# A change to a kernel

A Trainium2 kernel in raw Bass. Each change is traced through the code before it is run; then its result is given, and at the end why.

## The inputs

From the reference program:

~~~python
kernel_name = 'mk_adj_preln_d4_adj_r2_e38b14'
~~~

The reference program's inputs, by name, type and shape:

~~~text
x: float32 [64, 128, 384]
adj: float32 [64, 128, 128]
L0_gnn_Wq: float32 [384, 384]
L0_gnn_Wk: float32 [384, 384]
L0_gnn_Wv: float32 [384, 384]
L0_gnn_bv: float32 [384]
L0_gnn_Wo: float32 [384, 384]
L0_gnn_bo: float32 [384]
L1_gnn_W_left: float32 [384, 384]
L1_gnn_b_left: float32 [384]
L1_gnn_W_self: float32 [384, 384]
L1_gnn_b_self: float32 [384]
L1_gnn_W_right: float32 [384, 384]
L1_gnn_b_right: float32 [384]
L1_gnn_gamma: float32 [384]
L1_gnn_beta: float32 [384]
L2_gnn_Wl: float32 [2, 384, 384]
L2_gnn_bl: float32 [2, 384]
L2_gnn_Ws: float32 [2, 384, 384]
L2_gnn_bs: float32 [2, 384]
L2_gnn_Wr: float32 [2, 384, 384]
L2_gnn_br: float32 [2, 384]
L2_gnn_ln_w: float32 [2, 384]
L2_gnn_ln_b: float32 [2, 384]
L3_gnn_Wq: float32 [384, 384]
L3_gnn_Wk: float32 [384, 384]
L3_gnn_Wv: float32 [384, 384]
L3_gnn_bv: float32 [384]
L3_gnn_Wo: float32 [384, 384]
L3_gnn_bo: float32 [384]
~~~

## The kernel

This version passes the check below. Parts that the changes do not touch are left out, as marked.

~~~python
from contextlib import ExitStack
import concourse.bass as bass
from concourse import mybir
F32 = mybir.dt.float32
F32R = mybir.dt.float32r
ALU = mybir.AluOpType
ACT = mybir.ActivationFunctionType
AX = mybir.AxisListType
GRAPHS, NODES, FEATURES, HEADS = 64, 128, 384, 12
HEAD = FEATURES // HEADS
CHUNKS = FEATURES // 128
PER_CHUNK = HEADS // CHUNKS
GROUP = 4
GROUPS = GRAPHS // GROUP
SCORES = HEADS
BANKS_PER_GROUP = GROUP * CHUNKS
SCALE = float(FEATURES) ** -0.5
EPS_IN, EPS_OUT, EPS_SUM = 1e-5, 1e-12, 1e-10
BIAS_TIMES = {"attention0": 2.0, "attention3": 1.0}
PASSES = ("attention0", "convolution1", "convolution2a", "convolution2b", "attention3")
WEIGHTS, VECTORS = 4, 5
def build(nc, x_in, adj_in, consts_in, weights_in, vectors_in, out):
    x1 = nc.dram_tensor("x_after_0", [GRAPHS, NODES, FEATURES], F32, kind="Internal").ap()
    x2 = nc.dram_tensor("x_after_1", [GRAPHS, NODES, FEATURES], F32, kind="Internal").ap()
    h2 = nc.dram_tensor("h_inside_2", [GRAPHS, NODES, FEATURES], F32, kind="Internal").ap()
    x3 = nc.dram_tensor("x_after_2", [GRAPHS, NODES, FEATURES], F32, kind="Internal").ap()
    source = (x_in, x1, x2, h2, x3)
    residual = (x_in, x1, None, x2, x3)
    target = (x1, x2, h2, x3, out)
    with ExitStack() as ctx:
        def sb(name, shape, dtype=F32):
            return ctx.enter_context(nc.sbuf_tensor(name, shape, dtype))
        def sem(name):
            return ctx.enter_context(nc.semaphore(name))
# ... lines 35 to 42 left out
        vectors = sb("vectors", [128, 2, VECTORS, FEATURES])
# ... lines 44 to 46 left out
        ys = sb("ys", [128, GROUP, FEATURES])
# ... lines 48 to 71 left out
        left, right, own, normed = (scratch[:, k * FEATURES:(k + 1) * FEATURES] for k in range(4))
# ... lines 73 to 91 left out
        bank = [ctx.enter_context(nc.psum_tensor(f"bank{i}", [128, 512], F32)) for i in range(8)]
# ... lines 93 to 99 left out
        pass_done = sem("pass_done")
        weights_rounded, weights_split = sem("weights_rounded"), sem("weights_split")
        x_loaded, h_made = sem("x_loaded"), sem("h_made")
# ... lines 103 to 116 left out
        c_h_loaded = [sem(f"c_h_loaded{b}") for b in range(GROUP)]
        c_adj_loaded = [sem(f"c_adj_loaded{b}") for b in range(GROUP)]
        c_res_loaded = [sem(f"c_res_loaded{b}") for b in range(GROUP)]
        c_y_stored = [sem(f"c_y_stored{b}") for b in range(GROUP)]
        gT_made, gT_kept, gT_rounded = sem("gT_made"), sem("gT_kept"), sem("gT_rounded")
        gT_split, u_made = sem("gT_split"), sem("u_made")
        left_made, left_kept = sem("left_made"), sem("left_kept")
        right_made, right_kept = sem("right_made"), sem("right_kept")
        own_made, own_copied, own_kept = sem("own_made"), sem("own_copied"), sem("own_kept")
# ... lines 126 to 132 left out
        o_normed, o_scaled, o_shifted, c_y_kept = (
            sem("o_normed"), sem("o_scaled"), sem("o_shifted"), sem("c_y_kept"))
        matrices = [len(ms) for ms in weights_in]
        def loads_of_weight(p, w):
            return 16 * sum(1 for count in matrices[:p + 1] if w < count)
        def splits_of_weight(p, w):
            return sum(matrices[:p]) + w + 1
        def flat(ap):
            return ap.rearrange("p a b -> p (a b)")
        def vector(p, v):
            return vectors[:, p % 2, v, :]
        def finish_pass(eng, p):
            eng.drain().then_inc(pass_done, 1)
            eng.wait_ge(pass_done, 5 * (p + 1))
        def first_group(p):
            return GROUPS if PASSES[p] == "attention3" else 0 if p == 0 else GROUPS * (p - 1)
        def is_attention(p):
            return PASSES[p].startswith("attention")
        def normalises(p):
            return PASSES[p] != "convolution2b"
        def normalised(p, n):
            return n - first_group(p) + GROUPS * sum(1 for q in range(p) if normalises(q))
        def next_normalised(p, n, last):
            if not last:
                return normalised(p, n + 1) if normalises(p) else None
            more = p + 1 < len(PASSES) and normalises(p + 1)
            return normalised(p + 1, first_group(p + 1)) if more else None
        def groups_of(eng, p, body):
            n0 = first_group(p)
            body(n0, 0, True, False)
            with eng.Fori(1, GROUPS - 1) as i:
                body(i + n0, i, False, False)
            body(n0 + GROUPS - 1, GROUPS - 1, False, True)
        block = ctx.enter_context(nc.Block())
        @block.sync
        def _(sp):
            def graphs(dram, i):
                return dram[bass.ts(i, GROUP)].rearrange("b n d -> n b d")
            def graph(dram, i, b):
                return dram[bass.ds(i * GROUP + b, 1)].rearrange("b n d -> (b n) d")
            def load_weight(p, w):
                sp.dma_start(weights[:, w], weights_in[p][w].rearrange("(c k) n -> k c n", k=128)
                             ).then_inc(weight_loaded[w], 16)
            def load_vectors(p):
                for v, vec in enumerate(vectors_in[p]):
                    sp.dma_start(vector(p, v), vec.partition_broadcast(128)).then_inc(vectors_loaded[p], 16)
            def load_next_params(p):
                if p + 1 < len(PASSES):
                    sp.wait_ge(weights_split, sum(matrices[:p + 1]))
                    for w in range(matrices[p + 1]):
                        load_weight(p + 1, w)
                    load_vectors(p + 1)
            def wait_stored(p, groups):
                stored = a_y_stored if is_attention(p) else c_y_stored
                for s in stored:
                    sp.wait_ge(s, 16 * (first_group(p) + groups))
# ... lines 189 to 194 left out
            def load_adj(i):
                sp.dma_start(adj[:], graphs(adj_in, i)).then_inc(a_adj_loaded, 16)
            def load_adj_of_graph(i, b):
                sp.dma_start(adj[:, b], graph(adj_in, i, b)).then_inc(c_adj_loaded[b], 16)
            def attention(p):
# ... lines 200 to 203 left out
                def store(n, i, half):
                    sp.wait_ge(a_y_kept, GROUP * n + 2 * half + 2)
                    sp.dma_start(pairs[half, :, i], ys[:, 2 * half:2 * half + 2]).then_inc(a_y_stored[half], 16)
                def body(n, i, first, last):
                    if next_normalised(p, n, last) is not None:
                        sp.wait_ge(x_held, 2 * n + 2)
                        load_x(p, i, last)
                    if not first:
                        store(n - 1, i - 1, 1)
                    if not last or p + 1 < len(PASSES):
                        sp.wait_ge(scores_kept, BANKS_PER_GROUP * n + BANKS_PER_GROUP)
                    if not last:
                        load_adj(i + 1)
                    elif p + 1 < len(PASSES):
                        for b in range(GROUP):
                            load_adj_of_graph(0, b)
                    store(n, i, 0)
                    if last:
                        store(n, i, 1)
                groups_of(sp, p, body)
            def convolution(p):
                if residual[p] is not None:
                    for b in range(GROUP):
                        sp.dma_start(res[:, b], graph(residual[p], 0, b)).then_inc(c_res_loaded[b], 16)
                load_next_params(p)
                wait_stored(p - 1, GROUPS)
                def store(i, b, count, more):
                    sp.wait_ge(c_y_kept, count)
                    sp.dma_start(graph(target[p], i, b), ys[:, b]).then_inc(c_y_stored[b], 16)
                    if more and residual[p] is not None:
                        sp.dma_start(res[:, b], graph(residual[p], i + 1, b)).then_inc(c_res_loaded[b], 16)
                def body(n, i, first, last):
                    following = next_normalised(p, n, last)
                    if following is not None:
                        sp.wait_ge(h_made, GROUP * following)
                        load_x(p, i, last)
                    for b in range(GROUP):
                        sp.wait_ge(e_adj_done, GROUP * n + b + 1)
                        if not last:
                            load_adj_of_graph(i + 1, b)
                        elif not is_attention(p + 1):
                            load_adj_of_graph(0, b)
                        elif b == GROUP - 1:
                            load_adj(0)
                        if not last and not normalises(p):
                            sp.wait_ge(gT_made, GROUP * n + b + 1)
                            sp.dma_start(hs[:, b], graph(source[p], i + 1, b)).then_inc(c_h_loaded[b], 16)
                        if last and not normalises(p + 1):
                            sp.wait_ge(gT_made, GROUP * n + b + 1)
                            sp.wait_ge(c_y_stored[b], 16 * (first_group(p) + 1))
                            sp.dma_start(hs[:, b], graph(source[p + 1], 0, b)).then_inc(c_h_loaded[b], 16)
                        if b > 0:
                            store(i, b - 1, GROUP * n + b, not last)
                        elif not first:
                            store(i - 1, GROUP - 1, GROUP * n, True)
                    if last:
                        store(i, GROUP - 1, GROUP * n + GROUP, False)
                groups_of(sp, p, body)
            sp.dma_start(xs[:], graphs(x_in, 0)).then_inc(x_loaded, 16)
            sp.dma_start(consts[:], consts_in).then_inc(consts_loaded, 16)
            for w in range(matrices[0]):
                load_weight(0, w)
                if w == 1:
                    load_adj(0)
            load_vectors(0)
            for p in range(len(PASSES)):
                (attention if is_attention(p) else convolution)(p)
                finish_pass(sp, p)
            wait_stored(len(PASSES) - 1, GROUPS)
        @block.tensor
        def _(pe):
            def product(to, left_high, left_low, right_high, right_low, c):
                pe.matmul(to, left_high, right_high, start=c == 0, stop=False)
                pe.matmul(to, left_high, right_low, start=False, stop=False)
                return pe.matmul(to, left_low, right_high, start=False, stop=c == CHUNKS - 1)
            def attention(p):
                WQ, WK, WV, WO = range(4)
                def transpose_h(n, c, first):
                    if c == 0:
                        pe.wait_ge(h_made, GROUP * normalised(p, n) + GROUP)
                    if c < 2 and not first:
                        pe.wait_ge(v_kept, GROUP * n - GROUP + 3 + c)
# ... lines 286 to 445 left out
            def convolution(p):
                WL, WR, WS = range(3)
                def project(n, b, w, to, kept, made, first):
                    if first and b == 0:
                        pe.wait_ge(weights_split, splits_of_weight(p, w))
                    pe.wait_ge(gT_split, GROUP * n + b + 1)
                    pe.wait_ge(kept, GROUP * n + b)
                    for c in range(CHUNKS):
                        mm = product(to[:, 0:FEATURES], gT_high[:, b % 2, c], gT_low[:, b % 2, c],
                                     weights_high[:, w, c], weights_low[:, w, c], c)
                    mm.then_inc(made, 1)
                def transpose_attn(n, b):
                    pe.wait_ge(attn_done, GROUP * n + b + 1)
                    pe.wait_ge(attnT_kept, GROUP * n + b)
                    pe.transpose(attnT_bank[:, 0:128], attn[:], ident).then_inc(attnT_made, 1)
                def transpose_g(n, b):
                    if normalises(p):
                        pe.wait_ge(h_made, GROUP * normalised(p, n) + b + 1)
                    else:
                        pe.wait_ge(c_h_loaded[b], 16 * (n - first_group(p)) + 16)
                    pe.wait_ge(gT_rounded, GROUP * n + b)
                    for c in range(CHUNKS):
                        mm = pe.transpose(gT_bank[:, c * 128:(c + 1) * 128], hs[:, b, c * 128:(c + 1) * 128], ident)
                    mm.then_inc(gT_made, 1)
                def gram(n, b):
                    pe.wait_ge(gT_kept, GROUP * n + b + 1)
                    pe.wait_ge(u_exp_done, GROUP * n + b)
                    for c in range(CHUNKS):
                        mm = pe.matmul(u_bank[:, 0:128], gT[:, b % 2, c], gT[:, b % 2, c],
                                       start=c == 0, stop=c == CHUNKS - 1)
                    mm.then_inc(u_made, 1)
                def mix(n, b):
                    pe.wait_ge(mix_kept, GROUP * n + b)
                    pe.wait_ge(attnT_kept, GROUP * n + b + 1)
                    pe.wait_ge(left_kept, GROUP * n + b + 1)
                    pe.matmul(mix_bank[:, 0:FEATURES], attn_leftT[:], left[:], start=True, stop=False)
                    pe.wait_ge(right_kept, GROUP * n + b + 1)
                    pe.matmul(mix_bank[:, 0:FEATURES], attn_rightT[:], right[:], start=False, stop=True
                              ).then_inc(mix_made, 1)
                def body(n, i, first, last):
                    for b in range(GROUP):
                        more = not (last and b == GROUP - 1)
                        n1, b1 = (n, b + 1) if b + 1 < GROUP else (n + 1, 0)
                        project(n, b, WL, left_bank, left_kept, left_made, first)
                        transpose_attn(n, b)
                        if more:
                            transpose_g(n1, b1)
                        project(n, b, WR, right_bank, right_kept, right_made, first)
                        if more:
                            gram(n1, b1)
                        project(n, b, WS, own_bank, own_copied, own_made, first)
                        mix(n, b)
                n0 = first_group(p)
                transpose_g(n0, 0)
                gram(n0, 0)
                groups_of(pe, p, body)
            pe.wait_ge(consts_loaded, 16)
            for p in range(len(PASSES)):
                (attention if is_attention(p) else convolution)(p)
                finish_pass(pe, p)
        @block.scalar
        def _(act):
            def normalise(number, b):
                if b == 0:
                    act.wait_ge(rstd_done, number + 1)
                act.activation(hs[:, b], xs[:, b], ACT.Relu, bias=shift[:, b:b + 1],
                               scale=rstd[:, b:b + 1]).then_inc(h_made, 1)
            def round_weight(p, w):
                act.wait_ge(weight_loaded[w], loads_of_weight(p, w))
                act.copy(flat(weights_high[:, w]), flat(weights[:, w])).then_inc(weights_rounded, 1)
            def attention(p):
                def round_hT(n, c):
                    act.wait_ge(hT_made, CHUNKS * n + c + 1)
                    act.copy(flat(hT_high[:, c]), proj_bank[c % 2][:, :]).then_inc(hT_rounded, 1)
                def keep_q(n, m):
                    act.wait_ge(q_made, CHUNKS * n + m + 1)
                    act.mul(flat(qT[:, m]), proj_bank[(m + 1) % 2][:, :], SCALE).then_inc(q_kept, 1)
# ... lines 523 to 528 left out
                def exponentials(n, b):
                    act.wait_ge(max_taken, GROUP * n + b + 1)
                    act.activation(probs[:, b], probs[:, b], ACT.Exp).then_inc(exp_done, 1)
                def keep_probsT(n, b, m):
                    t = CHUNKS * b + m
                    act.wait_ge(probsT_made, BANKS_PER_GROUP * n + t + 1)
                    act.copy(flat(probsT[:, m]), probsT_bank[t % 2][:, :]).then_inc(probsT_kept, 1)
                def round_headsT(n, b):
                    act.wait_ge(headsT_made, GROUP * n + b + 1)
                    act.copy(flat(headsT_high[:, b % 2]), headsT_bank[:, 0:FEATURES]).then_inc(headsT_rounded, 1)
# ... lines 539 to 543 left out
                def keep_all_probsT(n, b):
                    for m in range(CHUNKS):
                        keep_probsT(n, b, m)
                def body(n, i, first, last):
                    following = next_normalised(p, n, last)
                    if not first:
                        keep_all_probsT(n - 1, 2)
                    hold_x(n)
                    if not first:
                        round_headsT(n - 1, 2)
                    if not first:
                        keep_probsT(n - 1, 3, 0)
                        keep_probsT(n - 1, 3, 1)
                    exponentials(n, 0)
                    if not first:
                        keep_probsT(n - 1, 3, 2)
                    if not first:
                        round_headsT(n - 1, 3)
                    exponentials(n, 1)
                    keep_all_probsT(n, 0)
                    if following is not None:
                        normalise(following, 0)
                    round_headsT(n, 0)
                    keep_probsT(n, 1, 0)
                    keep_probsT(n, 1, 1)
                    if following is not None:
                        for b in (1, 2, 3):
                            normalise(following, b)
                    keep_probsT(n, 1, 2)
                    if not last:
                        for c in range(CHUNKS):
                            round_hT(n + 1, c)
                        round_headsT(n, 1)
                        keep_q(n + 1, 0)
                        exponentials(n, 2)
                        keep_q(n + 1, 1)
                        keep_q(n + 1, 2)
                        exponentials(n, 3)
                        keep_k(n + 1, 0)
                        keep_k(n + 1, 1)
                        keep_k(n + 1, 2)
                    else:
                        exponentials(n, 2)
                        round_headsT(n, 1)
                        exponentials(n, 3)
                        keep_all_probsT(n, 2)
                        round_headsT(n, 2)
                        keep_all_probsT(n, 3)
                        round_headsT(n, 3)
# ... lines 593 to 606 left out
            def convolution(p):
                def keep_gT(n, b):
                    act.wait_ge(gT_made, GROUP * n + b + 1)
                    act.copy(flat(gT[:, b % 2]), gT_bank[:, 0:FEATURES]).then_inc(gT_kept, 1)
                    act.copy(flat(gT_high[:, b % 2]), gT_bank[:, 0:FEATURES]).then_inc(gT_rounded, 1)
                def copy_own(n, b):
                    act.wait_ge(own_made, GROUP * n + b + 1)
                    act.wait_ge(mix_kept, GROUP * n + b)
                    act.copy(own[:], own_bank[:, 0:FEATURES]).then_inc(own_copied, 1)
                def exponentials(n, b):
                    act.wait_ge(u_max_found, GROUP * n + b + 1)
                    act.mul(neg_max_scaled[:], neg_max[:], SCALE).then_inc(u_max_scaled, 1)
                    act.wait_ge(u_max_scaled, GROUP * n + b + 1)
                    act.activation(e[:], u_bank[:, 0:128], ACT.Exp, bias=neg_max_scaled[:], scale=SCALE,
                                   accum_out=e_sum[:]).then_inc(u_exp_done, 1)
                def normalise_out(count, b):
                    act.wait_ge(o_rstd_done, count)
                    act.activation(normed[:], mixed[:, b % 2], ACT.Identity, bias=o_shift[:, b % 2:b % 2 + 1],
                                   scale=o_rstd[:, b % 2:b % 2 + 1]).then_inc(o_normed, 1)
                def body(n, i, first, last):
                    following = next_normalised(p, n, last)
                    for b in range(GROUP):
                        more = not (last and b == GROUP - 1)
                        n1, b1 = (n, b + 1) if b + 1 < GROUP else (n + 1, 0)
                        if more:
                            keep_gT(n1, b1)
                        if b > 0 or not first:
                            normalise_out(GROUP * n + b, (b - 1) % GROUP)
                        if more:
                            exponentials(n1, b1)
                        copy_own(n, b)
                        if b == 2 and following is not None:
                            for b2 in range(GROUP):
                                normalise(following, b2)
                    if last:
                        normalise_out(GROUP * n + GROUP, GROUP - 1)
                n0 = first_group(p)
                round_weight(p, 0)
                keep_gT(n0, 0)
                round_weight(p, 1)
                exponentials(n0, 0)
                round_weight(p, 2)
                groups_of(act, p, body)
            for b in range(GROUP):
                normalise(0, b)
            for p in range(len(PASSES)):
                (attention if is_attention(p) else convolution)(p)
                finish_pass(act, p)
        @block.gpsimd
        def _(pool):
            def reciprocal_deviation(n):
                pool.wait_ge(var_done, n + 1)
                pool.tensor_tensor(rstd[:], var_eps[:], minus_half[:], ALU.pow).then_inc(pow_done, 1)
                pool.wait_ge(pow_done, n + 1)
                pool.tensor_tensor(shift[:], neg_mean[:], rstd[:], ALU.mult).then_inc(rstd_done, 1)
            def attention(p):
                BV, BO = range(2)
                pool.wait_ge(vectors_loaded[p], 16 * len(vectors_in[p]))
                def keep_residual(n, b, first):
                    if not first:
                        pool.wait_ge(a_y_kept, GROUP * (n - 1) + b + 1)
                    if b < 2:
                        pool.wait_ge(x_loaded, 16 * normalised(p, n) + 16)
                        x_of = xs[:, b]
                    else:
# ... lines 672 to 684 left out
                def body(n, i, first, last):
                    for b in (0, 1):
                        keep_residual(n, b, first)
                    if not first:
                        normalise_probs(n - 1, 3)
                    take_max(n, 0)
                    take_max(n, 1)
                    normalise_probs(n, 0)
                    normalise_probs(n, 1)
                    following = next_normalised(p, n, last)
                    if following is not None:
                        reciprocal_deviation(following)
                    for b in (2, 3):
                        keep_residual(n, b, first)
                    take_max(n, 2)
                    take_max(n, 3)
                    normalise_probs(n, 2)
                    if last:
                        normalise_probs(n, 3)
                groups_of(pool, p, body)
            def convolution(p):
                BL, BR, BS, GAMMA, BETA = range(5)
                def add_own_bias(n, b):
                    pool.wait_ge(own_copied, GROUP * n + b + 1)
                    pool.tensor_tensor(own[:], own[:], vector(p, BS), ALU.add).then_inc(own_kept, 1)
                def split_gT(n, b):
                    pool.wait_ge(gT_rounded, GROUP * n + b + 1)
                    pool.tensor_tensor(flat(gT_low[:, b % 2]), flat(gT[:, b % 2]), flat(gT_high[:, b % 2]).bitcast(F32),
                                       ALU.subtract).then_inc(gT_split, 1)
                def out_deviation(count, b):
                    pool.wait_ge(o_var, count)
                    pool.tensor_tensor(o_rstd[:, b % 2:b % 2 + 1], o_var_eps[:], minus_half[:, 0:1], ALU.pow
                                       ).then_inc(o_pow, 1)
                    pool.wait_ge(o_pow, count)
                    pool.tensor_tensor(o_shift[:, b % 2:b % 2 + 1], o_neg_mean[:], o_rstd[:, b % 2:b % 2 + 1],
                                       ALU.mult).then_inc(o_rstd_done, 1)
                def scale_and_shift(count):
                    pool.wait_ge(o_normed, count)
                    pool.tensor_tensor(normed[:], normed[:], vector(p, GAMMA), ALU.mult).then_inc(o_scaled, 1)
                    pool.wait_ge(o_scaled, count)
                    pool.tensor_tensor(normed[:], normed[:], vector(p, BETA), ALU.add).then_inc(o_shifted, 1)
                def body(n, i, first, last):
                    following = next_normalised(p, n, last)
                    for b in range(GROUP):
                        n1, b1 = (n, b + 1) if b + 1 < GROUP else (n + 1, 0)
                        if b > 0 or not first:
                            out_deviation(GROUP * n + b, (b - 1) % GROUP)
                        if not (last and b == GROUP - 1):
                            split_gT(n1, b1)
                        if b > 0 or not first:
                            scale_and_shift(GROUP * n + b)
                        add_own_bias(n, b)
                        if b == 1 and following is not None:
                            reciprocal_deviation(following)
                    if last:
                        out_deviation(GROUP * n + GROUP, GROUP - 1)
                        scale_and_shift(GROUP * n + GROUP)
                split_gT(first_group(p), 0)
                pool.wait_ge(vectors_loaded[p], 16 * len(vectors_in[p]))
                groups_of(pool, p, body)
            pool.memset(minus_half[:], -0.5)
            pool.memset(kT[:], 0.0).then_inc(keys_zeroed, 1)
            pool.wait_ge(keys_zeroed, 1)
            reciprocal_deviation(0)
# ... lines 749 to 753 left out
        def _(dve):
            def wait_in_memset(sem_, value):
                dve.wait_ge(sem_, value)
                dve.memset(spare[:], 0.0)
            def split_weight(p, w):
                dve.wait_ge(weight_loaded[w], loads_of_weight(p, w))
                dve.wait_ge(weights_rounded, splits_of_weight(p, w))
                dve.tensor_tensor(flat(weights_low[:, w]), flat(weights[:, w]), flat(weights_high[:, w]).bitcast(F32),
                                  ALU.subtract).then_inc(weights_split, 1)
            def wait_stored_before(p, b):
                if is_attention(p) and p > 0:
                    dve.wait_ge(c_y_stored[b], 16 * (first_group(p - 1) + GROUPS))
                elif not is_attention(p) and is_attention(p - 1):
                    dve.wait_ge(a_y_stored[b // 2], 16 * (first_group(p - 1) + GROUPS))
            def moments_of(n):
                dve.wait_ge(x_loaded, 16 * n + 16)
                for b in range(GROUP):
                    ins = dve.bn_stats(stats[:, b], xs[:, b])
                ins.then_inc(bn_done, 1)
                wait_in_memset(bn_done, n + 1)
                for b in range(GROUP):
                    ins = dve.bn_aggr(moments[:, b], stats[:, b])
                ins.then_inc(mv_done, 1)
                dve.wait_ge(mv_done, n + 1)
                dve.tensor_scalar(neg_mean[:], moments[:, :, 0], -1.0, None, ALU.mult)
                dve.tensor_scalar(var_eps[:], moments[:, :, 1], EPS_IN, None, ALU.add).then_inc(var_done, 1)
            def attention(p):
                BV, BO = range(2)
                n0 = first_group(p)
                def split_hT(n, c):
                    dve.wait_ge(hT_rounded, CHUNKS * n + c + 1)
                    dve.tensor_tensor(flat(hT_low[:, c]), proj_bank[c % 2][:, :], flat(hT_high[:, c]).bitcast(F32),
                                      ALU.subtract).then_inc(hT_kept, 1)
# ... lines 787 to 793 left out
                def split_headsT(n, b):
                    dve.wait_ge(headsT_rounded, GROUP * n + b + 1)
                    dve.tensor_tensor(flat(headsT_low[:, b % 2]), headsT_bank[:, 0:FEATURES],
                                      flat(headsT_high[:, b % 2]).bitcast(F32), ALU.subtract).then_inc(headsT_kept, 1)
# ... lines 798 to 813 left out
                def find_max(n, b):
                    dve.wait_ge(scores_kept, BANKS_PER_GROUP * n + CHUNKS * b + CHUNKS)
                    dve.tensor_reduce(row_max[:, b], probs[:, b], AX.X, ALU.max).then_inc(max_found, 1)
                def find_abs(n, b):
                    dve.tensor_reduce(row_abs[:, b], probs[:, b], AX.X, ALU.max, apply_absolute_value=True
                                      ).then_inc(abs_found, 1)
# ... lines 820 to 827 left out
                def keep_y(n, b):
                    dve.wait_ge(a_y_stored[b // 2], 16 * n)
                    dve.wait_ge(res_made, GROUP * n + b + 1)
                    dve.wait_ge(y_made, GROUP * n + b + 1)
                    dve.tensor_tensor(ys[:, b], y_bank[:, 0:FEATURES], res[:, b], ALU.add).then_inc(a_y_kept, 1)
                def body(n, i, first, last):
                    for m in range(CHUNKS):
                        add_bias(n, 0, m)
                    if not first:
                        invert_sums(n - 1, 3)
                    keep_v(n, 0)
                    find_max(n, 0)
                    find_abs(n, 0)
                    keep_v(n, 1)
                    if not first:
                        split_headsT(n - 1, 2)
                    for m in range(CHUNKS):
                        add_bias(n, 1, m)
                    find_max(n, 1)
                    find_abs(n, 1)
                    invert_sums(n, 0)
                    if not first:
                        keep_y(n - 1, 2)
                        split_headsT(n - 1, 3)
                    add_bias(n, 2, 0)
                    keep_v(n, 2)
                    add_bias(n, 2, 1)
                    keep_v(n, 3)
                    invert_sums(n, 1)
                    add_bias(n, 2, 2)
                    if not first:
                        keep_y(n - 1, 3)
                    following = next_normalised(p, n, last)
                    if following is not None:
                        moments_of(following)
                    add_bias(n, 3, 0)
                    split_headsT(n, 0)
                    add_bias(n, 3, 1)
                    find_max(n, 2)
                    add_bias(n, 3, 2)
                    find_abs(n, 2)
                    if not last:
                        split_hT(n + 1, 0)
                        split_hT(n + 1, 1)
                    keep_y(n, 0)
                    if not last:
                        split_hT(n + 1, 2)
                        split_headsT(n, 1)
                    find_max(n, 3)
                    if not last:
                        find_abs(n, 3)
                        keep_y(n, 1)
                        invert_sums(n, 2)
                        for m in range(CHUNKS):
                            keep_k(n + 1, m)
                    else:
                        find_abs(n, 3)
                        invert_sums(n, 2)
                        split_headsT(n, 1)
                        invert_sums(n, 3)
                        keep_y(n, 1)
                        split_headsT(n, 2)
                        keep_y(n, 2)
                        split_headsT(n, 3)
                        keep_y(n, 3)
# ... lines 893 to 895 left out
                for w in (1, 2, 3):
                    split_weight(p, w)
                dve.wait_ge(vectors_loaded[p], 16 * len(vectors_in[p]))
                if p == 0:
                    dve.wait_ge(keys_zeroed, 1)
# ... lines 901 to 903 left out
                for m in range(CHUNKS):
                    keep_k(n0, m)
                groups_of(dve, p, body)
            def convolution(p):
                BL, BR, BS, GAMMA, BETA = range(5)
                n0 = first_group(p)
                residuals = 0 if p == 1 else -GROUPS
                def keep_side(n, b, to, bank_, v, made, kept):
                    dve.wait_ge(made, GROUP * n + b + 1)
                    dve.tensor_tensor(to[:], bank_[:, 0:FEATURES], vector(p, v), ALU.add).then_inc(kept, 1)
                def split_attn(n, b):
                    dve.wait_ge(attnT_made, GROUP * n + b + 1)
                    dve.tensor_tensor(attn_leftT[:], attnT_bank[:, 0:128], later, ALU.mult)
                    dve.tensor_tensor(attn_rightT[:], attnT_bank[:, 0:128], earlier, ALU.mult).then_inc(attnT_kept, 1)
                def find_max(n, b):
                    dve.wait_ge(u_made, GROUP * n + b + 1)
                    dve.tensor_reduce(neg_max[:], u_bank[:, 0:128], AX.X, ALU.max, negate=True).then_inc(u_max_found, 1)
                def attention_rows(n, b):
                    dve.wait_ge(c_adj_loaded[b], 16 * n + 16)
                    dve.wait_ge(u_exp_done, GROUP * n + b + 1)
                    dve.tensor_tensor_reduce(out=e_adj[:], in0=e[:], in1=adj[:, b], scale=1.0, scalar=0.0,
                                             op0=ALU.mult, op1=ALU.add, accum_out=e_adj_sum[:]).then_inc(e_adj_done, 1)
                    dve.wait_ge(e_adj_done, GROUP * n + b + 1)
                    dve.scalar_tensor_tensor(out=denom[:], in0=e_sum[:], scalar=EPS_SUM, in1=e_adj_sum[:],
                                             op0=ALU.mult, op1=ALU.add).then_inc(denom_done, 1)
                    dve.wait_ge(denom_done, GROUP * n + b + 1)
                    dve.reciprocal(inv_denom[:], denom[:]).then_inc(denom_inverted, 1)
                    dve.wait_ge(denom_inverted, GROUP * n + b + 1)
                    dve.tensor_scalar(attn[:], e_adj[:], inv_denom[:], None, ALU.mult).then_inc(attn_done, 1)
                    dve.wait_ge(attn_done, GROUP * n + b + 1)
                    dve.tensor_tensor_reduce(out=attn_ident[:], in0=attn[:], in1=ident, scale=1.0, scalar=0.0,
                                             op0=ALU.mult, op1=ALU.add, accum_out=diag[:, b % 2:b % 2 + 1]
                                             ).then_inc(diag_done, 1)
                def mix_own(n, b):
                    dve.wait_ge(own_kept, GROUP * n + b + 1)
                    dve.wait_ge(diag_done, GROUP * n + b + 1)
                    dve.wait_ge(mix_made, GROUP * n + b + 1)
                    dve.scalar_tensor_tensor(out=mixed[:, b % 2], in0=own[:], scalar=diag[:, b % 2:b % 2 + 1],
                                             in1=mix_bank[:, 0:FEATURES], op0=ALU.mult, op1=ALU.add
                                             ).then_inc(mix_kept, 1)
                    dve.wait_ge(mix_kept, GROUP * n + b + 1)
                    dve.bn_stats(o_stats[:], mixed[:, b % 2]).then_inc(o_bn, 1)
                    wait_in_memset(o_bn, GROUP * n + b + 1)
                    dve.bn_aggr(o_moments[:], o_stats[:]).then_inc(o_mv, 1)
                    dve.wait_ge(o_mv, GROUP * n + b + 1)
                    dve.tensor_scalar(o_neg_mean[:], o_moments[:, 0:1], -1.0, None, ALU.mult)
                    dve.tensor_scalar(o_var_eps[:], o_moments[:, 1:2], EPS_OUT, None, ALU.add).then_inc(o_var, 1)
                def keep_y(n, b, count):
                    dve.wait_ge(c_y_stored[b], 16 * n)
                    if residual[p] is not None:
                        dve.wait_ge(c_res_loaded[b], 16 * (n + residuals) + 16)
                    dve.wait_ge(o_shifted, count)
                    if residual[p] is not None:
                        dve.scalar_tensor_tensor(out=ys[:, b], in0=normed[:], scalar=0.0, in1=res[:, b],
                                                 op0=ALU.max, op1=ALU.add).then_inc(c_y_kept, 1)
                    else:
                        dve.tensor_scalar(ys[:, b], normed[:], 0.0, None, ALU.max).then_inc(c_y_kept, 1)
                def body(n, i, first, last):
                    following = next_normalised(p, n, last)
                    for b in range(GROUP):
                        more = not (last and b == GROUP - 1)
                        n1, b1 = (n, b + 1) if b + 1 < GROUP else (n + 1, 0)
                        keep_side(n, b, left, left_bank, BL, left_made, left_kept)
                        split_attn(n, b)
                        keep_side(n, b, right, right_bank, BR, right_made, right_kept)
                        if b == 1 and following is not None:
                            moments_of(following)
                        if more:
                            find_max(n1, b1)
                            attention_rows(n1, b1)
                        if b > 0:
                            keep_y(n, b - 1, GROUP * n + b)
                        elif not first:
                            keep_y(n - 1, GROUP - 1, GROUP * n)
                        mix_own(n, b)
                    if last:
                        keep_y(n, GROUP - 1, GROUP * n + GROUP)
                split_weight(p, 0)
                find_max(n0, 0)
                split_weight(p, 1)
                split_weight(p, 2)
                attention_rows(n0, 0)
                dve.wait_ge(vectors_loaded[p], 16 * len(vectors_in[p]))
                for b in range(GROUP):
                    wait_stored_before(p, b)
                groups_of(dve, p, body)
            dve.wait_ge(consts_loaded, 16)
            moments_of(0)
# ... lines 992 to 994 left out
def kernel(x, adj, L0_gnn_Wq, L0_gnn_Wk, L0_gnn_Wv, L0_gnn_bv, L0_gnn_Wo, L0_gnn_bo, L1_gnn_W_left, L1_gnn_b_left,
# ... lines 996 to 1003 left out
    def give(name, a):
        arrays[name] = np.ascontiguousarray(a)
        return nc.dram_tensor(name, arrays[name].shape, mybir.dt.from_np(arrays[name].dtype),
                              kind="ExternalInput").ap()
# ... lines 1008 to 1016 left out
    vectors = (
        (L0_gnn_bv, L0_gnn_bo),
        (L1_gnn_b_left, L1_gnn_b_right, L1_gnn_b_self, L1_gnn_gamma, L1_gnn_beta),
        (L2_gnn_bl[0], L2_gnn_br[0], L2_gnn_bs[0], L2_gnn_ln_w[0], L2_gnn_ln_b[0]),
        (L2_gnn_bl[1], L2_gnn_br[1], L2_gnn_bs[1], L2_gnn_ln_w[1], L2_gnn_ln_b[1]),
        (L3_gnn_bv, L3_gnn_bo),
# ... lines 1023 to 1026 left out
    out = nc.dram_tensor("y_out", (GRAPHS, NODES, FEATURES), F32, kind="ExternalOutput").ap()
# ... lines 1028 to 1030 left out
~~~

## The check

Each version is built for the chip and then run in the instruction-level simulator with its race detector on. The run must end, and the outputs must be finite and agree with the reference within bounds. A version can fail by a data race, a semaphore race, a deadlock, NaN or inf, wrong values, a read of memory that it has not written, or a refusal by the build. The simulator fills memory that was never written with NaN and refuses most reads of bytes that still belong to an earlier tile. The race detector takes semaphore waits and drains, with what follows from them, as order. Queue order serves between TensorE's matmuls and transposes, except in the row-tile case below; on another engine it does not order a compute instruction's write after an earlier compute instruction's read, whatever the distance. It also counts as data races, when nothing orders them, two engines on one PSUM bank and 32-partition quadrant, reads included; two matmuls from different row tiles of one tiling mode into one bank and quadrant; and two Pool instructions in which different Q7 cores both read or both write the same 16 partitions, the cores being counted from each operand's start partition. A wait on an engine's compute instruction covers its earlier compute instructions. Most reads of SBUF or PSUM bytes last written under another tensor's name are refused, padding included.

## Change 1, to the kernel above

~~~diff
--- before.py
+++ after.py
@@ -141,9 +141,19 @@
             return ap.rearrange("p a b -> p (a b)")
         def vector(p, v):
             return vectors[:, p % 2, v, :]
+        def goes_on(p):
+            return 0 <= p < len(PASSES) - 1 and PASSES[p].startswith("convolution") and PASSES[p + 1].startswith("convolution")
         def finish_pass(eng, p):
-            eng.drain().then_inc(pass_done, 1)
-            eng.wait_ge(pass_done, 5 * (p + 1))
+            if not goes_on(p):
+                eng.drain().then_inc(pass_done, 1)
+                eng.wait_ge(pass_done, 5 * sum(1 for q in range(p + 1) if not goes_on(q)))
+        def after(p, n, b, last):
+            n1, b1 = (n, b + 1) if b + 1 < GROUP else (n + 1, 0)
+            ends = last and b == GROUP - 1
+            return not ends or goes_on(p), n1, b1, p + 1 if ends and goes_on(p) else p
+        def before(p, b, first):
+            starts = first and b == 0
+            return not starts or goes_on(p - 1), (b - 1) % GROUP, p - 1 if starts else p
         def first_group(p):
             return GROUPS if PASSES[p] == "attention3" else 0 if p == 0 else GROUPS * (p - 1)
         def is_attention(p):
@@ -226,10 +236,10 @@
                     for b in range(GROUP):
                         sp.dma_start(res[:, b], graph(residual[p], 0, b)).then_inc(c_res_loaded[b], 16)
                 load_next_params(p)
-                wait_stored(p - 1, GROUPS)
-                def store(i, b, count, more):
+                wait_stored(p - 1, GROUPS - 1 if goes_on(p - 1) else GROUPS)
+                def store(of, i, b, count, more):
                     sp.wait_ge(c_y_kept, count)
-                    sp.dma_start(graph(target[p], i, b), ys[:, b]).then_inc(c_y_stored[b], 16)
+                    sp.dma_start(graph(target[of], i, b), ys[:, b]).then_inc(c_y_stored[b], 16)
                     if more and residual[p] is not None:
                         sp.dma_start(res[:, b], graph(residual[p], i + 1, b)).then_inc(c_res_loaded[b], 16)
                 def body(n, i, first, last):
@@ -253,11 +263,14 @@
                             sp.wait_ge(c_y_stored[b], 16 * (first_group(p) + 1))
                             sp.dma_start(hs[:, b], graph(source[p + 1], 0, b)).then_inc(c_h_loaded[b], 16)
                         if b > 0:
-                            store(i, b - 1, GROUP * n + b, not last)
+                            store(p, i, b - 1, GROUP * n + b, not last)
                         elif not first:
-                            store(i - 1, GROUP - 1, GROUP * n, True)
-                    if last:
-                        store(i, GROUP - 1, GROUP * n + GROUP, False)
+                            store(p, i - 1, GROUP - 1, GROUP * n, True)
+                        elif goes_on(p - 1):
+                            store(p - 1, GROUPS - 1, GROUP - 1, GROUP * n, False)
+                            wait_stored(p - 1, GROUPS)
+                    if last and not goes_on(p):
+                        store(p, i, GROUP - 1, GROUP * n + GROUP, False)
                 groups_of(sp, p, body)
             sp.dma_start(xs[:], graphs(x_in, 0)).then_inc(x_loaded, 16)
             sp.dma_start(consts[:], consts_in).then_inc(consts_loaded, 16)
@@ -458,11 +471,11 @@
                     pe.wait_ge(attn_done, GROUP * n + b + 1)
                     pe.wait_ge(attnT_kept, GROUP * n + b)
                     pe.transpose(attnT_bank[:, 0:128], attn[:], ident).then_inc(attnT_made, 1)
-                def transpose_g(n, b):
-                    if normalises(p):
-                        pe.wait_ge(h_made, GROUP * normalised(p, n) + b + 1)
+                def transpose_g(of, n, b):
+                    if normalises(of):
+                        pe.wait_ge(h_made, GROUP * normalised(of, n) + b + 1)
                     else:
-                        pe.wait_ge(c_h_loaded[b], 16 * (n - first_group(p)) + 16)
+                        pe.wait_ge(c_h_loaded[b], 16 * (n - first_group(of)) + 16)
                     pe.wait_ge(gT_rounded, GROUP * n + b)
                     for c in range(CHUNKS):
                         mm = pe.transpose(gT_bank[:, c * 128:(c + 1) * 128], hs[:, b, c * 128:(c + 1) * 128], ident)
@@ -484,20 +497,20 @@
                               ).then_inc(mix_made, 1)
                 def body(n, i, first, last):
                     for b in range(GROUP):
-                        more = not (last and b == GROUP - 1)
-                        n1, b1 = (n, b + 1) if b + 1 < GROUP else (n + 1, 0)
+                        more, n1, b1, of = after(p, n, b, last)
                         project(n, b, WL, left_bank, left_kept, left_made, first)
                         transpose_attn(n, b)
                         if more:
-                            transpose_g(n1, b1)
+                            transpose_g(of, n1, b1)
                         project(n, b, WR, right_bank, right_kept, right_made, first)
                         if more:
                             gram(n1, b1)
                         project(n, b, WS, own_bank, own_copied, own_made, first)
                         mix(n, b)
                 n0 = first_group(p)
-                transpose_g(n0, 0)
-                gram(n0, 0)
+                if not goes_on(p - 1):
+                    transpose_g(p, n0, 0)
+                    gram(n0, 0)
                 groups_of(pe, p, body)
             pe.wait_ge(consts_loaded, 16)
             for p in range(len(PASSES)):
@@ -626,26 +639,36 @@
                 def body(n, i, first, last):
                     following = next_normalised(p, n, last)
                     for b in range(GROUP):
-                        more = not (last and b == GROUP - 1)
-                        n1, b1 = (n, b + 1) if b + 1 < GROUP else (n + 1, 0)
+                        more, n1, b1, of = after(p, n, b, last)
+                        another, b_before, _ = before(p, b, first)
                         if more:
                             keep_gT(n1, b1)
-                        if b > 0 or not first:
-                            normalise_out(GROUP * n + b, (b - 1) % GROUP)
+                        if of > p:
+                            act.wait_ge(left_made, GROUP * n1)
+                            round_weight(of, 0)
+                        if another:
+                            normalise_out(GROUP * n + b, b_before)
                         if more:
                             exponentials(n1, b1)
+                        if of > p:
+                            act.wait_ge(right_made, GROUP * n1)
+                            round_weight(of, 1)
                         copy_own(n, b)
+                        if of > p:
+                            act.wait_ge(own_made, GROUP * n1)
+                            round_weight(of, 2)
                         if b == 2 and following is not None:
                             for b2 in range(GROUP):
                                 normalise(following, b2)
-                    if last:
+                    if last and not goes_on(p):
                         normalise_out(GROUP * n + GROUP, GROUP - 1)
                 n0 = first_group(p)
-                round_weight(p, 0)
-                keep_gT(n0, 0)
-                round_weight(p, 1)
-                exponentials(n0, 0)
-                round_weight(p, 2)
+                if not goes_on(p - 1):
+                    round_weight(p, 0)
+                    keep_gT(n0, 0)
+                    round_weight(p, 1)
+                    exponentials(n0, 0)
+                    round_weight(p, 2)
                 groups_of(act, p, body)
             for b in range(GROUP):
                 normalise(0, b)
@@ -718,28 +741,30 @@
                     pool.wait_ge(o_pow, count)
                     pool.tensor_tensor(o_shift[:, b % 2:b % 2 + 1], o_neg_mean[:], o_rstd[:, b % 2:b % 2 + 1],
                                        ALU.mult).then_inc(o_rstd_done, 1)
-                def scale_and_shift(count):
+                def scale_and_shift(of, count):
                     pool.wait_ge(o_normed, count)
-                    pool.tensor_tensor(normed[:], normed[:], vector(p, GAMMA), ALU.mult).then_inc(o_scaled, 1)
+                    pool.tensor_tensor(normed[:], normed[:], vector(of, GAMMA), ALU.mult).then_inc(o_scaled, 1)
                     pool.wait_ge(o_scaled, count)
-                    pool.tensor_tensor(normed[:], normed[:], vector(p, BETA), ALU.add).then_inc(o_shifted, 1)
+                    pool.tensor_tensor(normed[:], normed[:], vector(of, BETA), ALU.add).then_inc(o_shifted, 1)
                 def body(n, i, first, last):
                     following = next_normalised(p, n, last)
                     for b in range(GROUP):
-                        n1, b1 = (n, b + 1) if b + 1 < GROUP else (n + 1, 0)
-                        if b > 0 or not first:
-                            out_deviation(GROUP * n + b, (b - 1) % GROUP)
-                        if not (last and b == GROUP - 1):
+                        more, n1, b1, _ = after(p, n, b, last)
+                        another, b_before, of = before(p, b, first)
+                        if another:
+                            out_deviation(GROUP * n + b, b_before)
+                        if more:
                             split_gT(n1, b1)
-                        if b > 0 or not first:
-                            scale_and_shift(GROUP * n + b)
+                        if another:
+                            scale_and_shift(of, GROUP * n + b)
                         add_own_bias(n, b)
                         if b == 1 and following is not None:
                             reciprocal_deviation(following)
-                    if last:
+                    if last and not goes_on(p):
                         out_deviation(GROUP * n + GROUP, GROUP - 1)
-                        scale_and_shift(GROUP * n + GROUP)
-                split_gT(first_group(p), 0)
+                        scale_and_shift(p, GROUP * n + GROUP)
+                if not goes_on(p - 1):
+                    split_gT(first_group(p), 0)
                 pool.wait_ge(vectors_loaded[p], 16 * len(vectors_in[p]))
                 groups_of(pool, p, body)
             pool.memset(minus_half[:], -0.5)
@@ -907,7 +932,9 @@
             def convolution(p):
                 BL, BR, BS, GAMMA, BETA = range(5)
                 n0 = first_group(p)
-                residuals = 0 if p == 1 else -GROUPS
+                def residual_of(of, n):
+                    with_one = sum(1 for q in range(of) if not is_attention(q) and residual[q] is not None)
+                    return 16 * (n - first_group(of) + GROUPS * with_one) + 16
                 def keep_side(n, b, to, bank_, v, made, kept):
                     dve.wait_ge(made, GROUP * n + b + 1)
                     dve.tensor_tensor(to[:], bank_[:, 0:FEATURES], vector(p, v), ALU.add).then_inc(kept, 1)
@@ -948,12 +975,12 @@
                     dve.wait_ge(o_mv, GROUP * n + b + 1)
                     dve.tensor_scalar(o_neg_mean[:], o_moments[:, 0:1], -1.0, None, ALU.mult)
                     dve.tensor_scalar(o_var_eps[:], o_moments[:, 1:2], EPS_OUT, None, ALU.add).then_inc(o_var, 1)
-                def keep_y(n, b, count):
+                def keep_y(of, n, b, count):
                     dve.wait_ge(c_y_stored[b], 16 * n)
-                    if residual[p] is not None:
-                        dve.wait_ge(c_res_loaded[b], 16 * (n + residuals) + 16)
+                    if residual[of] is not None:
+                        dve.wait_ge(c_res_loaded[b], residual_of(of, n))
                     dve.wait_ge(o_shifted, count)
-                    if residual[p] is not None:
+                    if residual[of] is not None:
                         dve.scalar_tensor_tensor(out=ys[:, b], in0=normed[:], scalar=0.0, in1=res[:, b],
                                                  op0=ALU.max, op1=ALU.add).then_inc(c_y_kept, 1)
                     else:
@@ -961,8 +988,8 @@
                 def body(n, i, first, last):
                     following = next_normalised(p, n, last)
                     for b in range(GROUP):
-                        more = not (last and b == GROUP - 1)
-                        n1, b1 = (n, b + 1) if b + 1 < GROUP else (n + 1, 0)
+                        more, n1, b1, of = after(p, n, b, last)
+                        another, b_before, of_before = before(p, b, first)
                         keep_side(n, b, left, left_bank, BL, left_made, left_kept)
                         split_attn(n, b)
                         keep_side(n, b, right, right_bank, BR, right_made, right_kept)
@@ -970,19 +997,25 @@
                             moments_of(following)
                         if more:
                             find_max(n1, b1)
+                        if of > p:
+                            split_weight(of, 0)
+                        if more:
                             attention_rows(n1, b1)
-                        if b > 0:
-                            keep_y(n, b - 1, GROUP * n + b)
-                        elif not first:
-                            keep_y(n - 1, GROUP - 1, GROUP * n)
+                        if of > p:
+                            split_weight(of, 1)
+                        if another:
+                            keep_y(of_before, n if b > 0 else n - 1, b_before, GROUP * n + b)
                         mix_own(n, b)
-                    if last:
-                        keep_y(n, GROUP - 1, GROUP * n + GROUP)
-                split_weight(p, 0)
-                find_max(n0, 0)
-                split_weight(p, 1)
-                split_weight(p, 2)
-                attention_rows(n0, 0)
+                        if of > p:
+                            split_weight(of, 2)
+                    if last and not goes_on(p):
+                        keep_y(p, n, GROUP - 1, GROUP * n + GROUP)
+                if not goes_on(p - 1):
+                    split_weight(p, 0)
+                    find_max(n0, 0)
+                    split_weight(p, 1)
+                    split_weight(p, 2)
+                    attention_rows(n0, 0)
                 dve.wait_ge(vectors_loaded[p], 16 * len(vectors_in[p]))
                 for b in range(GROUP):
                     wait_stored_before(p, b)
~~~

### Trace

1. The hunks, in order.
- Helpers: `goes_on`, `after` and `before` are new. `finish_pass` drains only where the pass does not go on, with `pass_done` targets recounted.
- SP convolution: `wait_stored` is lowered to `GROUPS - 1`. `store` takes `of`. The last store of a pass moves into the next pass's first body. This touches `ys`, DRAM targets and `c_y_stored`.
- PE: `transpose_g` takes `of`. The next pass's first transpose and gram move to the end of the previous pass. This touches `gT_bank`, `u_bank`, `hs`.
- ACT: the next pass's `round_weight` calls move into the last graph, behind waits on `left_made`, `right_made`, `own_made`. This touches `weights_high`.
- Pool: `scale_and_shift` takes `of`. The last graph's output work moves into the next pass. This touches `normed` and `vectors`.
- DVE: `residual_of`, `keep_y(of, ...)` and interleaved `split_weight`. This touches `ys`, `res`, `weights_low`.

2. `goes_on` is true for p = 1 and p = 2 only (p = 3 is followed by attention3, and p = -1 is excluded by `0 <= p`). `pass_done` targets are 5 after pass 0, 10 after pass 3 and 15 after pass 4. Five engines add one each time. The counts agree, so passes 1, 2 and 3 run with no barrier between them.

3. Could the hand-over from pass 1 to pass 2 deadlock? The last graph is n = 15, b = 3, with n1 = 16 and count 64. PE's `transpose_g(2, 16, 0)` waits `h_made` >= 4 * 32 + 1 = 129. ACT makes `normalise(32, 0..3)` at b = 2 of the same group, after Pool's and DVE's work at b = 1. ACT then waits `left_made` >= 64, given by `project(15, 3, WL)`, which PE issues before that transpose. `right_made` >= 64 comes before `gram`. `own_made` >= 64 needs `own_copied` >= 63, already given. DVE's splits follow in the order 8, 9, 10. `split_weight(2, 2)` stands after `mix_own(15, 3)`, which needs `copy_own(15, 3)`, and ACT issues that before `round_weight(2, 2)`. No cycle appears.

4. Are the weight buffers safe? `weights_high[:, 0]` is rewritten after `left_made` >= 64, so after the last WL read. `weights_high[:, 1]` and `[:, 2]` follow `right_made` and `own_made` the same way. `weights_low[:, w]` is written after `weights_rounded` reaches 8, 9, 10, each of which follows those waits. PE in pass 2 waits `weights_split` >= 8, 9, 10. The raw `weights` for pass 2 were loaded in `convolution(1)` after `weights_split` >= 7. Closed.

5. Does the last `keep_y` of pass 1 see the right counts? In pass 2's first body, b = 0, DVE runs `keep_y(1, 15, 3, 64)`. `c_y_stored[3]` >= 240 is met by fifteen stores. `residual_of(1, 15)` = 16 * 15 + 16 = 256: the loads of `res[:, 3]` are group 0 and then one for each of groups 1 to 15, the last through `store(p, i - 1, GROUP - 1, GROUP * n, True)` at i = 15. For pass 3, `with_one` counts pass 1 only, so n = 32 gives 16 * 16 + 16 = 272, the seventeenth load. For pass 2 the residual is None. Closed.

6. Is the deferred store ordered with DRAM readers? SP at pass 2 waits `c_y_stored` >= 240, so groups 0 to 14 of x2 are complete. At b = 0 it waits `e_adj_done` >= 65, given by `attention_rows(16, 0)`, which needs `c_adj_loaded[0]` >= 272, and that load was issued in pass 1's last body. Then `store(p - 1, GROUPS - 1, GROUP - 1, GROUP * n, False)` runs and `wait_stored(1, 16)` follows. Group 15 of x2 is read only when i reaches 14. The lines of `load_x` are left out, but its calls come after those waits. For pass 3, `hs[:, b]` of group 0 waits `c_y_stored[b]` >= 16 * 17. Group 15 of h2 is loaded in body i = 14, after `wait_stored(2, 16)`. Closed.

7. `res` at pass 3: SP issues `sp.dma_start(res[:, b], graph(residual[p], 0, b))`. The last pass-1 read of `res` is in `keep_y(1, 15, 3, 64)`, and SP has waited `c_y_kept` >= 64 in pass 2's first body. Closed by that wait.

8. `vectors` has two slots: `vectors[:, p % 2, v, :]`. Pass 1 and pass 3 both use slot 1. Who still reads slot 1 as pass 1's when pass 3's vectors arrive? The loads are issued by `load_next_params(2)` at the start of `convolution(2)`:
`sp.wait_ge(weights_split, sum(matrices[:p + 1]))` with 4 + 3 + 3 = 10, then `load_weight(3, w)`, then `sp.dma_start(vector(p, v), ...)` for v = 0..4 into slot 1. `residual[2]` is None, so nothing precedes the wait in that pass.
The last readers of slot 1 from pass 1 are now in pass 2's first Pool body. There, `before(2, 0, True)` returns `of` = 1, and `scale_and_shift(1, 64)` reads `vector(of, GAMMA)` and `vector(of, BETA)`.

9. Does `weights_split` >= 10 cover those reads? It is given by `split_weight(2, 2)` on DVE, just after `mix_own(15, 3)`. That covers `mix_own`'s instructions and what they waited for: `own_kept` 64 (so the BS read is over) and the `keep_side` reads of BL and BR. It also carries `weights_rounded` >= 10, given by ACT after `copy_own(15, 3)`. ACT's `normalise_out(64, 3)` comes only in pass 2's first body, after `keep_gT(16, 1)`. Pool's multiply waits `o_normed` >= 64, which comes from that `normalise_out`. So the GAMMA and BETA reads lie downstream of `mix_own(15, 3)`, on a branch that the wait does not include.

10. Could SP hold another order? Its waits in pass 1's last body reach `c_y_kept` >= 63 (the store of b = 2), `e_adj_done` >= 64 and the `h_made` values; none implies `o_shifted` 64. Its wait on `c_y_kept` >= 64 stands in the pass 2 body, after the vector loads are issued. Pool waits `vectors_loaded[2]`, not `vectors_loaded[3]`, so nothing orders the DMA before the read either (and that order would give the wrong vectors). Before the change the drain in `finish_pass`, now skipped for p = 1, covered this reuse, and so did SP's wait on `c_y_kept` >= 64, which then stood in pass 1's last body.

11. Does the other slot have the same fault? At p = 3, `load_next_params(3)` writes attention3's two vectors into slot 0, v = 0 and 1. The late pass-2 reads are GAMMA = 3 and BETA = 4, so the bytes differ. BL and BR of pass 2 are read before `split_weight(3, 2)`. At p = 1 the barrier after pass 0 still stands. The fault is confined to the load of pass 3's vectors.

12. Weighing: counts, DRAM hand-over, weights and residuals close, and no deadlock is seen. One unordered pair remains on every schedule: the SP DMA writes to `vectors[:, 1, 3]` and `vectors[:, 1, 4]` against Pool's reads of pass 1's GAMMA and BETA for its last graph. If the DMA wins, one graph would also come out wrong, but the race detector meets the unordered pair first. The forecast is a data race in SBUF.

Verdict before the run: it fails with a data race (chance of passing: 4 in 100).

### Result

The version failed with a data race.

~~~text
RaceCondition: Single-core race (core 0)
WRITE(vectors) without proper synchronization with prior op READ(vectors) which is Pool instruction #651, but this WRITE is only synchronized with Pool instructions through #647. The current op is SDMA packets on HWDGE queue of SP (qSPDynamicHW) engines 0,1,2,3,4,5,6,7,8,9,10,11,12,13,14,15 (#305 on engine 0).
Prior Instruction I-6371 :  PL TensorTensor wait:S[o_normed]>=64 out=[dt.float32@probs_set+1152:[[6144, 128], [1, 384]]] in=[dt.float32@probs_set+1152:[[6144, 128], [1, 384]], dt.float32@vectors_set+3072:[[3840, 128], [1, 384]]] op=AluOpType.mult  update:S[o_scaled]++1
Current Instruction I-319 :  SP DMACopy out=[dt.float32@vectors_set+3072:[[3840, 128], [1, 384]]] in=[dt.float32@vector3_3_set:[[0, 128], [1, 384]]] queue=qSPDynamicHW mode=Copy oob_is_err=True cce_op=AluOpType.bypass single_packet=False ant_dge_precooked=True  update:S[vectors_loaded3]+=16
~~~

## Trying a fix

Steps 8 to 10 found this fault. The SP write at `vectors_set+3072` is `vector3_3` landing on slot 1, v = 3; the prior read is Pool's GAMMA multiply, #651, waiting `o_normed` >= 64, while SP is ordered only through Pool #647. The BETA load needs the same order, through `o_shifted` 64.

~~~diff
--- before.py
+++ after.py
@@ -192,4 +192,6 @@
                     for w in range(matrices[p + 1]):
                         load_weight(p + 1, w)
+                    if goes_on(p - 1):
+                        sp.wait_ge(o_shifted, GROUP * first_group(p))
                     load_vectors(p + 1)
             def wait_stored(p, groups):
~~~

At p = 2 the wait is `o_shifted` >= 64, given by the BETA add of pass 1's last graph, so both late reads precede the load. The risk is a deadlock: that add needs `keep_gT(16, 1)`, hence `transpose_attn(16, 0)` and `c_adj_loaded[0]`, whose load SP issued in pass 1's last body. At p = 3 the target is 128 and its `hs` and `adj` loads are likewise issued earlier. No cycle is seen; a hidden second fault remains possible. Chance of passing: 91 in 100.

The patched version passed the check.

The pass confirms that the wait orders pass 3's vector loads after the late GAMMA and BETA reads, with no deadlock; the patched version was not run on a chip. It cures the fault. SP gives up issuing those loads, and its work queued behind them, before that tail ends. At p = 3 the wait is more order than needed: the load writes v = 0 and 1, the late reads take 3 and 4.

## Why change 1 failed

The deciding rule, from the check's text, is that waits and drains give order. Before the change, SP's wait on `c_y_kept` >= 64 in pass 1's last body, and after it the drains of pass 1 and the wait on `pass_done` >= 10, held SP until Pool's tail was over. A chip could be harmed too: the Trainium skill's overview says that engines synchronize only through semaphores. Pass 1's last graph could then be scaled with pass 3's values (not run).

The trace in hindsight. The forecast of a data race was right. Step 9 decided it: `weights_split` >= 10 leaves Pool's late reads on "a branch that the wait does not include". The result settles step 10's question whether SP holds another order: it does not. The patched version bears out, for the simulator, the counts and hand-overs of steps 2 to 7, which the repair leaves alone, and the absence of a deadlock.

One sentence of step 6 is too wide. It says that the calls of the left-out `load_x` come after those waits. The call in pass 1's last body, and the one in pass 2's first body, which stands ahead of the loop over `b`, come before `wait_stored(1, 16)`. Only the later calls, the one at i = 14 among them, come after it, and that is what the step needs for group 15. The BETA write of step 12 has the same fault by the code; the message names only GAMMA.

To carry over. When a barrier between passes is removed and a pass's tail work moves into the next pass, check each double-buffered parameter slot: the wait before its reload must cover the moved tail's last read of the bytes that the reload overwrites, not only the last use of the weights loaded with it.
